# A change to a kernel

A Trainium2 kernel in Tile. Each change is traced through the code before it is run; then its result is given, and at the end why.

## The inputs

From the reference program:

~~~python
kernel_name = 'mk_xattn_ffn_d4_seqx_r8_414ad1'
~~~

The reference program's inputs, by name, type and shape:

~~~text
x: float32 [4, 256, 256]
ctx_1024: float32 [4, 512, 128]
mask_BxS2_bf1: bool [4, 512]
L0_xattn_Wq: float32 [256, 256]
L0_xattn_bq: float32 [256]
L0_xattn_Wk: float32 [128, 256]
L0_xattn_bk: float32 [256]
L0_xattn_Wv: float32 [128, 256]
L0_xattn_bv: float32 [256]
L0_xattn_Wkv_dca: float32 [128, 512]
L0_xattn_bkv_dca: float32 [512]
L0_xattn_qn_w: float32 [16]
L0_xattn_qn_b: float32 [16]
L0_xattn_kn_w: float32 [16]
L0_xattn_kn_b: float32 [16]
L0_xattn_kn_dca_w: float32 [16]
L0_xattn_kn_dca_b: float32 [16]
L0_xattn_Wo: float32 [256, 256]
L0_xattn_bo: float32 [256]
L0_ffn_A: float32 [64, 16, 256]
L0_ffn_B: float32 [64, 256, 16]
L0_ffn_W: float32 [256, 256]
L0_ffn_bias: float32 [256]
L1_xattn_Wq: float32 [256, 2048]
L1_xattn_Wk: float32 [128, 1024]
L1_xattn_Wv: float32 [128, 1024]
L1_xattn_Wo: float32 [2048, 256]
L1_ffn_gate_weight: float32 [8, 256]
L1_ffn_w_gate: float32 [8, 176, 256]
L1_ffn_w_up: float32 [8, 176, 256]
L1_ffn_w_down: float32 [8, 256, 176]
L1_ffn_sw_gate: float32 [352, 256]
L1_ffn_sw_up: float32 [352, 256]
L1_ffn_sw_down: float32 [256, 352]
L2_xattn_Wq: float32 [256, 2048]
L2_xattn_Wk: float32 [128, 1024]
L2_xattn_Wv: float32 [128, 1024]
L2_xattn_Wo: float32 [2048, 256]
L2_ffn_Wg: float32 [2, 256]
L2_ffn_W0a: float32 [512, 256]
L2_ffn_b0a: float32 [512]
L2_ffn_W0b: float32 [256, 512]
L2_ffn_b0b: float32 [256]
L2_ffn_W1a: float32 [512, 256]
L2_ffn_b1a: float32 [512]
L2_ffn_W1b: float32 [256, 512]
L2_ffn_b1b: float32 [256]
L3_xattn_Wq: float32 [256, 2048]
L3_xattn_Wk: float32 [128, 1024]
L3_xattn_Wv: float32 [128, 1024]
L3_xattn_Wo: float32 [2048, 256]
L3_ffn_W_r: float32 [256, 1]
L3_ffn_b_r: float32 [1]
L3_ffn_W1: float32 [256, 1024]
L3_ffn_b1: float32 [1024]
L3_ffn_W2: float32 [1024, 256]
L3_ffn_b2: float32 [256]
L3_ffn_position_ids: int32 [4, 512]
L3_ffn_cache_position: int32 [512]
~~~

## The kernel

This version passes the check below. Parts that the changes do not touch are left out, as marked.

~~~python
import math
from contextlib import ExitStack
import concourse.bass as bass
import concourse.tile as tile
from concourse import mybir
from concourse.masks import make_identity
from concourse._compat import with_exitstack
F32 = mybir.dt.float32
U8 = mybir.dt.uint8
I32 = mybir.dt.int32
AF = mybir.ActivationFunctionType
ALU = mybir.AluOpType
AX = mybir.AxisListType
PSUM = bass.MemoryType.PSUM
P = 128
B, S, D = 4, 256, 256
NC = S // P
# ... lines 18 to 27 left out
MOST = 20
# ... lines 29 to 37 left out
def general_path(ctx: ExitStack, tc: tile.TileContext, t, out: bass.AP):
    nc = tc.nc
    const = ctx.enter_context(tc.tile_pool(name="g_const", bufs=1))
# ... lines 41 to 43 left out
    psum = ctx.enter_context(tc.tile_pool(name="g_psum", bufs=2, space=PSUM))
    def bank(tag, shape, name):
        return psum.tile(shape, F32, tag=tag, name=name, bufs={"s": 3, "o": 1}.get(tag, 2))
    x_sb = []
# ... lines 48 to 99 left out
        after = layernorm(0, f"{name}_0")
# ... lines 101 to 138 left out
    with ExitStack() as c0:
        l0 = c0.enter_context(tc.tile_pool(name="g_l0", bufs=1))
# ... lines 141 to 324 left out
    with tc.tile_pool(name="g_maskp", bufs=1) as mp:
# ... lines 326 to 330 left out
    def attention(L, m_sb, n_sb):
        with tc.tile_pool(name=f"g_att{L}", bufs=2) as ap:
            for b, xnT in normalised(f"a{L}"):
                outs = []
# ... lines 335 to 398 left out
    with tc.tile_pool(name="g_f0", bufs=2) as fp:
# ... lines 400 to 469 left out
    with tc.tile_pool(name="g_f1", bufs=2) as fp:
# ... lines 471 to 562 left out
    with tc.tile_pool(name="g_f2", bufs=2) as fp:
# ... lines 564 to 629 left out
    slots = late.tile([P, KSEL], F32, tag="slots", name="slots")
    nc.gpsimd.iota(
        slots, pattern=[[1, KSEL]], base=1, channel_multiplier=0, allow_small_or_imprecise_dtypes=True
    )
    attention(3, *mn)
    with tc.tile_pool(name="g_f3", bufs=1) as fp:
        xns = []
        pw = bank("mm", [P, S], "pw")
        for b in range(B):
            keep = fp.tile([P, NC, D], F32, tag=f"xn{b}", name=f"xn3_{b}")
            xn, xnT = layernorm(b, f"f3_{b}", keep=keep)
            xns.append(xn)
# ... lines 642 to 733 left out
        for b in range(B):
            i, r0 = b // 2, KSEL * (b % 2)
            res = fp.tile([P, NC, D], F32, tag="res", name=f"res{b}", bufs=2)
            for c in range(NC):
# ... lines 738 to 745 left out
                nc.vector.scalar_tensor_tensor(
                    res[:, c, :], xns[b][:, c, :], left_out[:, c, b : b + 1], x_sb[b][:, c, :],
# ... lines 748 to 754 left out
def bounded_path(ctx: ExitStack, tc: tile.TileContext, t, out: bass.AP, over):
    nc = tc.nc
    const = ctx.enter_context(tc.tile_pool(name="const", bufs=1))
    small = ctx.enter_context(tc.tile_pool(name="small", bufs=4))
    lnp = ctx.enter_context(tc.tile_pool(name="lnp", bufs=2))
# ... lines 760 to 766 stand in the diff
            return banks["ring"].tile(shape, F32, tag=tag, name=name, bufs={"o": 2, "ring": 6}[tag])
        return banks["psum"].tile(shape, F32, tag=tag, name=name, bufs={"s": 4, "mm": 2}.get(tag, 1))
    x_sb = [const.tile([P, NC, D], F32, tag=f"x{b}", name=f"x_sb{b}") for b in range(B)]
    c_sb = const.tile([P, B, NK, DC], F32, tag="c_sb", name="c_sb")
    def load_x(b):
        nc.sync.dma_start(x_sb[b], t["x"][b].rearrange("(p c) d -> p c d", c=NC))
    def load_c(b):
        (nc.sync if b else nc.scalar).dma_start(c_sb[:, b], t["ctx"][b].rearrange("(k p) c -> p k c", p=P))
    def load_fw(tag, shape, parts, name, pool=None, wait=False):
        w = (pool or fwp).tile(shape, F32, tag=tag, name=name)
        for dst, src in parts(w):
            if wait:
                waiting.append((dst, src))
# ... lines 780 to 782 left out
    waiting = []
# ... lines 784 to 788 left out
    def load_waiting(n=1):
        for dst, src in waiting[:n]:
            behind(nc.sync.dma_start(dst, src), done["head"])
        del waiting[:n]
# ... lines 793 to 804 left out
    class Norm:
        def __init__(self, b, name):
# ... lines 807 to 811 left out
            for c in range(NC):
                nc.vector.bn_stats(st[:, c, :], x_sb[b][:, c, :])
# ... lines 814 to 816 left out
        def tokens(self, keep=None):
            xn = keep if keep is not None else lnp.tile([P, NC, D], F32, tag="xn", name=f"xn_{self.name}")
            for c in range(NC):
                nc.vector.tensor_scalar(
                    xn[:, c, :], x_sb[self.b][:, c, :], self.mv[:, c, 0:1], self.rstd[:, c : c + 1],
                    ALU.subtract, ALU.mult,
                )
            return xn
# ... lines 825 to 834 left out
    def layernorm(b, name, keep=None):
        xn = Norm(b, name).tokens(keep)
        return xn, layernorm_T(xn, name)
    def normalised(name):
        after = layernorm(0, f"{name}_0")
# ... lines 840 to 845 left out
    def load_raw(L, i, after=None, tiles=None):
        wq, wk, wv, wo = (t[f"L{L}_{n}"] for n in ("wqT", "wkT", "wvT", "wo"))
        h0, g0 = 4 * i, 2 * i
        if tiles is None:
            tiles = [
                rawp.tile(shape, F32, tag=f"{n}_t", name=f"{n}_{L}_{i}")
                for n, shape in (("wq", [P, 4, D]), ("wk", [P, 2, DC]), ("wv", [P, 2, DC]), ("wo", [P, 4, D]))
            ]
        wq_t, wk_t, wv_t, wo_t = tiles
        for dst, src, a, z in ((wq_t, wq, h0, 4), (wk_t, wk, g0, 2), (wv_t, wv, g0, 2), (wo_t, wo, h0, 4)):
            dma = nc.sync.dma_start(dst, src[a * P : (a + z) * P, :].rearrange("(h e) d -> e h d", e=P))
            if after:
                behind(dma, after)
        raws[L, i] = wq_t, wk_t, wv_t, wo_t
    def folding(L, m_sb, n_sb):
        for i in range(4):
            h0 = 4 * i
            if (L, i) not in raws:
                load_raw(L, i)
            wq_t, wk_t, wv_t, wo_t = raws.pop((L, i))
            for g in range(2):
# ... lines 867 to 884 left out
                pn = bank("mm" if "ring" in banks else "os"[g], [P, 2, D], f"pn_{L}_{i}_{g}")
# ... lines 886 to 897 left out
        for _ in folding(L, *mn):
            pass
        return mn
    done = {}
# ... lines 902 to 905 left out
    with tc.manual_schedule(engines={E.PE, E.Activation, E.DVE, E.Pool}):
        c0 = ExitStack()
        l0 = c0.enter_context(tc.tile_pool(name="l0", bufs=1, side="right"))
# ... lines 909 to 1052 left out
        def project_v(b, later=None):
            for k0 in range(0, NK + 1, 2):
# ... lines 1055 to 1058 left out
                def kept(k0=k0, pv=pv):
# ... lines 1060 to 1106 left out
        cols = l0.tile([P, 4, 2], F32, tag="cols", name="cols")
        def columns_of_norms():
            wide = [P, 3, 2, HD0]
# ... lines 1110 to 1151 left out
        def transposed(b, c0, wait=False):
# ... lines 1153 to 1172 left out
            else:
                k0 = (c0 - NC) * P
                dst, src = kT[:, :, k0 : k0 + 2 * P], pt.rearrange("p c q t -> p q c t")
                wide = dst.rearrange("p q (c t) -> p q c t", c=2)
# ... lines 1177 to 1213 left out
        def quotient(b, hg, po, oT):
# ... lines 1215 to 1222 left out
            nc.vector.transpose(
                z.rearrange("p f (i x) -> p f i x", i=2), rz[:, :, :, None].to_broadcast([P, NB0, 2, HD0])
# ... lines 1225 to 1231 left out
        def output0(b, chunks=range(NC)):
            for c in chunks:
# ... lines 1234 to 1244 left out
                nc.gpsimd.tensor_tensor(x_sb[b][:, c, :], x_sb[b][:, c, :], y_sb, ALU.add)
# ... lines 1246 to 1249 left out
        class Arrows:
# ... lines 1251 to 1272 left out
            def routes(self):
# ... lines 1274 to 1285 left out
                route_b = route[:, :, None].to_broadcast([P, NA, RA])
# ... lines 1287 to 1289 left out
                nc.gpsimd.tensor_tensor(sq, route_b, v[:, None, :].to_broadcast([P, NA, RA]), ALU.mult)
            def turned(self):
# ... lines 1292 to 1300 left out
            def output(self):
# ... lines 1302 to 1311 left out
                nc.gpsimd.tensor_tensor(x_sb[b][:, c, :], x_sb[b][:, c, :], ys, ALU.add)
        warm(9)
        context_T(0)
        norm = Norm(0, "a0_0")
        last_context(0)
        mq = head_sums(by_head(wq0))
        xn = norm.tokens()
# ... lines 1319 to 1343 left out
        sc0.sum(NC, NC + 2)
        ones_of_values()
        sc0.root_aside(0, NC)
        last_context(1)
        sc0.sum(NC + 2, NQK)
# ... lines 1349 to 1355 stand in the diff
        sc0.scaled(NC, NC + 2)
        transposed(0, 2)
# ... lines 1358 to 1365 stand in the diff
        def ahead(b, i):
            n = b + 1
            if n < B:
                if i == (3 if n == 1 else 5):
                    scale[n].root()
                    scale[n].scaled()
                elif i == 7 and n > 1:
                    transposed(n, 4)
        def between(b, i):
            n = b + 1
            if n == 1:
# ... lines 1377 to 1382 left out
                elif i == 1:
# ... lines 1384 to 1386 left out
                elif i == 2:
                    scale[n].sum()
                    scale[n].power()
                elif i == 5:
                    transposed(n, 0)
                    transposed(n, 2)
                elif i == 6:
                    transposed(n, 4)
            elif n < B:
# ... lines 1396 to 1399 left out
                elif i == 1:
                    project_q(n)()
                elif i == 2:
# ... lines 1403 to 1406 left out
                elif i == 3:
                    project_v(n)
                    scale[n].sum()
                elif i == 4:
                    scale[n].power()
                elif i == 6:
# ... lines 1413 to 1421 stand in the diff
                output0(b - 1, (i - i0,))
            if b == 1:
                if i == 0:
                    bias_rows()
                elif i == 1:
                    bias_columns()
                elif i == 2:
                    output_bias()
            if b == B - 1:
# ... lines 1431 to 1434 left out
                elif i == 1:
# ... lines 1436 to 1440 left out
                elif i == 2:
                    score_bound()
                elif i == 3:
# ... lines 1444 to 1448 left out
            if b == B - 1:
                if i in (0, 2, 6):
                    norms["f", i // 2] = Norm(min(i // 2, 2), f"f0_{min(i // 2, 2)}")
                if i in (1, 3, 7):
                    xns["f", i // 2] = norms["f", i // 2].tokens()
# ... lines 1454 to 1461 left out
        before = None
# ... lines 1463 to 1486 left out
        arrows[0].turned()
        arrows[0].output()
        output0(B - 1)
        c0.close()
        late = ctx.enter_context(tc.tile_pool(name="late", bufs=1))
        mnp = ctx.enter_context(tc.tile_pool(name="mnp", bufs=1))
        raw1 = first.enter_context(ExitStack())
        rawp = raw1.enter_context(tc.tile_pool(name="raw1", bufs=2))
# ... lines 1495 to 1500 left out
        for n in range(B * NC):
            if n + 2 < B * NC:
                arrows[n + 2].routes()
            if n:
                arrows[n].turned()
            if n % NC == 0:
                if n + 3 < B * NC:
                    arrows[n + 3] = Arrows(n + 3)
# ... lines 1509 to 1514 stand in the diff
                k = n // NC + 2
                if k < B:
                    xnTs["f", k] = layernorm_T(xns["f", k + (k == 2)], f"f0_{k}")
                if n == 7:
                    first_xnT = layernorm_T(xn1, "a1_0")
                    next(fold)
                arrows[n].output()
                for _ in range((0, 0, 1, 1, 2, 2, 1, 0)[n]):
                    next(fold)
                if n + 3 < B * NC:
                    arrows[n + 3] = Arrows(n + 3)
# ... lines 1526 to 1533 stand in the diff
                xns["f", 3] = norm.tokens()
            if 2 <= n < 2 + B:
                b = n - 2
                c2 = w0.tile([P, NK, DC], F32, tag="z0", name=f"c2_{b}")
                for k in range(NK):
                    nc.scalar.activation(
                        c2[:, k], c_sb[:, b, k], AF.Square, accum_out=csq[:, b * NK + k : b * NK + k + 1]
# ... lines 1541 to 1548 stand in the diff
        bm = small.tile([P, 1], F32, tag="bm", name="bm")
        nc.vector.tensor_reduce(bm[:1], pb[:1, :], AX.X, ALU.max)
        yield
        pc = bank("mm", [P, P], "pbc")
        nc.tensor.transpose(pc[: B * NK, :], csq, ident)
# ... lines 1554 to 1564 left out
    NB = S // 32 * 2
    def attention(L, m_sb, n_sb, first_xnT=None, after=None, at_end=None, chunk=None, within=None):
        with tc.tile_pool(name=f"att{L}", bufs=2) as ap:
            xnTs, xns, xxs, norms, qTs, pqs, outs, sums = {}, {}, {}, {}, {}, {}, {}, {}
# ... lines 1569 to 1572 left out
            def s_sums(eng, a11, a12, a21, a22, s1, s2, s4):
                eng.tensor_tensor(s1, a21, a22, ALU.add)
                eng.tensor_tensor(s2, s1, a11, ALU.subtract)
                eng.tensor_tensor(s4, a12, s2, ALU.subtract)
                eng.tensor_tensor(a21, a11, a21, ALU.subtract)
            def t_sums(eng, b11, b12, b21, b22, t1, t2, t4, t3=None):
                eng.tensor_tensor(t1, b12, b11, ALU.subtract)
                eng.tensor_tensor(t2, b22, t1, ALU.subtract)
                eng.tensor_tensor(t4, b21, t2, ALU.subtract)
                eng.tensor_tensor(b12 if t3 is None else t3, b22, b12, ALU.subtract)
# ... lines 1583 to 1619 left out
            def seven(of, u, tag="mm", between=None):
                ps = []
                for n, which in (("a", (1, 6, 7, 5)), ("b", (2, 3, 4))):
# ... lines 1623 to 1625 left out
                    for k, pair in enumerate(of):
                        for at, i in enumerate(which):
                            lhsT, rhs = pair[i]
# ... lines 1629 to 1632 left out
                    ps.append(p)
                return ps
            def four(w, pa, pb):
# ... lines 1636 to 1638 left out
                nc.vector.tensor_tensor(w[:, 1::2, :], w[:, 1:3, :], pa[:, 3:4, :].to_broadcast([P, 2, P]), ALU.add)
# ... lines 1640 to 1647 left out
            def heads(b, hp):
                u = f"{L}_{b}_{hp}"
                pT = ap.tile([P, NK, 2 * S], F32, tag="pT", name=f"pT{u}")
                qT = qTs.pop((b, hp)).rearrange("p i s -> p (i s)")
# ... lines 1652 to 1665 left out
                done["head"] = nc.scalar.copy(raw, po).ins
                outs[b, hp] = raw
                half = ap.tile([P, 2, 2 * S], F32, tag="half", name=f"half{u}", bufs=1 if L == 1 else 2)
                if (b, hp) == units[-1]:
                    nc.gpsimd.tensor_tensor(half[:, 0], pT[:, 0], pT[:, 1], ALU.add)
                    return half, pT
                nc.gpsimd.tensor_tensor(half, pT[:, 0:2], pT[:, 2:4], ALU.add)
                return half, None
            def summed(b, hp, half, pT):
                u = f"{L}_{b}_{hp}"
                if pT is not None:
                    nc.vector.tensor_tensor(half[:, 1], pT[:, 2], pT[:, 3], ALU.add)
                part = half[:, 0]
                nc.vector.tensor_tensor(part, half[:, 0], half[:, 1], ALU.add)
                turned = ap.tile([P, NB, 32], F32, tag="turned", name=f"turned{u}")
                nc.vector.transpose(turned.rearrange("p f i -> p (f i)"), part)
                if hp % 4 == 0:
                    sums[b, hp // 4] = ap.tile([P, 4, NB], F32, tag="sums", name=f"sums{u}")
                nc.vector.tensor_reduce(sums[b, hp // 4][:, hp % 4, :], turned, AX.X, ALU.add)
            oxs, rzs = {}, {}
            def quotients(b, quarter):
                u = f"{L}_{b}_{quarter}"
                pz = bank("t", [P, 4, NB], f"pz{u}")
                nc.tensor.matmul(
                    pz.rearrange("p i f -> p (i f)"),
                    lhsT=quad,
                    rhs=sums.pop((b, quarter)).rearrange("p i f -> p (i f)"),
                    start=True,
                    stop=True,
                )
                rz = rzs[b, quarter] = ap.tile([P, 4, NB], F32, tag="rz", name=f"rz{u}")
                nc.vector.tensor_scalar(rz, pz, 1.0e-37, None, ALU.max)
                nc.vector.reciprocal(rz, rz)
            def divided(b, hp, eng):
# ... lines 1700 to 1705 stand in the diff
            class Output:
                def __init__(self, b, quarter):
                    self.b, self.u = b, f"{L}_{b}_{quarter}"
                    self.of = [
                        products(
                            o_blocks(outs.pop((b, hp))), [oxs[b, hp][:, i, :] for i in range(3)],
# ... lines 1712 to 1717 left out
                def add(self):
                    w = ap.tile([P, 4, P], F32, tag="qT", name=f"w{self.u}", bufs=3)
                    four(w, *self.ps)
                    x = x_sb[self.b].rearrange("p c (e d) -> p (c e) d", d=P)
                    nc.vector.tensor_tensor(x, x, w, ALU.add)
            def last_output(b, chunk=None):
                for c in range(NC):
                    py = bank("s", [P, D], f"py{L}_{c}")
                    for hp in range(H // 4, H // 2):
                        for j in range(2):
                            nc.tensor.matmul(
                                py,
                                lhsT=outs[b, hp][:, j * S + c * P : j * S + (c + 1) * P],
                                rhs=n_sb[:, 2 * hp + j, :],
                                start=(hp == H // 4 and j == 0),
                                stop=(hp == H // 2 - 1 and j == 1),
                            )
                    nc.vector.tensor_tensor(x_sb[b][:, c, :], x_sb[b][:, c, :], py, ALU.add)
                    if chunk:
# ... lines 1737 to 1742 stand in the diff
                        norms[b + 1] = Norm(b + 1, f"a{L}_{b + 1}")
                    elif hp == 3:
                        xns[b + 1] = norms[b + 1].tokens()
                if n == 0:
                    first_queries(1)
                    x_sums(0)
                elif n + 1 < len(units):
# ... lines 1750 to 1756 left out
                if n:
                    summed(*units[n - 1], *half)
# ... lines 1759 to 1764 left out
                half = heads(b, hp)
                if prev and i == 0:
                    quotients(*last)
                if prev and i in (1, 2):
                    for k in (2 * i - 2, 2 * i - 1):
                        divided(last[0], h0 + k, nc.gpsimd)
# ... lines 1771 to 1777 left out
                    if last != (B - 1, 0):
                        out.products()
                        out.add()
                if after:
# ... lines 1782 to 1789 stand in the diff
            last_output(B - 1, chunk)
    NMOST = (B * S * 2 + NE * (P - 1)) // P
    NBLK = MOST
    N8 = B * NC
    FR = NE * FE
    FL = FE - P
    f1s = ExitStack()
    fx = f1s.enter_context(tc.tile_pool(name="f1x", bufs=1))
# ... lines 1798 to 1800 left out
    waiting.append((gw, t["F1_gwT"].rearrange("(d p) e -> p d e", p=P)))
# ... lines 1802 to 1845 left out
    dram = f1s.enter_context(tc.tile_pool(name="f1d", bufs=1, space=bass.MemoryType.DRAM))
    xd = dram.tile([B * S, D], F32, tag="xd", name="xd")
    yd = dram.tile([NBLK * P, D], F32, tag="yd", name="yd")
# ... lines 1849 to 1853 left out
    begins = counted("begins", [P, NBLK + 1], [[P, NBLK + 1]])
# ... lines 1855 to 1875 left out
    def chosen(b):
# ... lines 1877 to 1888 left out
        def wide(a):
            return a[:, :, None].to_broadcast([P, NC, NE])
# ... lines 1891 to 1894 left out
        nc.vector.tensor_tensor(lg, pl, wide(mx), ALU.subtract)
# ... lines 1896 to 1901 left out
        nc.vector.tensor_tensor(sc[:, :, :NE], sc[:, :, :NE], wide(sm), ALU.mult)
# ... lines 1903 to 1916 left out
        nc.vector.tensor_tensor(cw[:, cs, :], cw[:, cs, :], wide(den), ALU.mult)
    ahead1 = {}
    def beside1(b, hp):
        if b == 0:
            load_waiting(2)
        if b > 0:
            if hp == 3:
                ahead1[b] = Norm(b - 1, f"f1_{b - 1}")
            elif hp == 4:
                ahead1[b] = ahead1[b].tokens()
            elif hp == 5:
                turned1(b - 1, ahead1[b])
            elif hp == 6:
# ... lines 1930 to 1932 left out
    with tc.manual_schedule(engines={E.PE, E.Activation, E.DVE, E.Pool}):
        back = ExitStack()
        backp = back.enter_context(tc.tile_pool(name="back", bufs=4, side="right"))
        with tc.tile_pool(name="f1", bufs=2) as fp:
# ... lines 1937 to 1943 left out
            class Shared:
# ... lines 1945 to 1965 left out
                def down(self, c):
                    py = self.py[c] = bank("mm", [P, D], f"pysh{self.b}_{c}")
                    for k in range(NS + 1):
                        m = min(P, FS - k * P)
                        nc.tensor.matmul(
                            py, lhsT=self.gT[:m, k, c * P : (c + 1) * P], rhs=wds[:m, k, :],
                            start=(k == 0), stop=(k == NS),
                        )
# ... lines 1974 to 1995 left out
                slot = tile8("slot", [P, N8, NE])
# ... lines 1997 to 2018 left out
            def lists():
                sl, ws = state["sl"], state["ws"]
                wide = [P, 2, N8, NBLK + 1]
# ... lines 2022 to 2041 left out
            def listed(units, beside):
# ... lines 2043 to 2045 left out
                for n in units:
                    if n in beside:
                        shared[beside[n][0]].gate([beside[n][1]])
                    i, c = divmod(n, N8)
                    at = lp.tile([P, P], F32, tag="at", name=f"at{n}", bufs=6)
# ... lines 2051 to 2054 left out
            def indices():
                who = tile8("who", [P, NBLK], I32, fp)
                nc.vector.tensor_copy(who, state["plist"][:, 0, :])
                wslot = tile8("wslot", [P, NBLK], F32, fp)
                nc.vector.tensor_copy(wslot, state["plist"][:, 1, :])
                where = backp.tile([P, 2, N8], I32, tag="where", name="where", bufs=1)
                nc.vector.tensor_scalar(where, state["sl"], float(NBLK * P - 1), None, ALU.min)
                ge = tile8("eb", [1, NBLK, NE - 1])
                nc.vector.scalar_tensor_tensor(
                    ge, state["bb"][:1, None, 1:].to_broadcast([1, NBLK, NE - 1]), float(P),
                    begins[:1, :NBLK, None].to_broadcast([1, NBLK, NE - 1]), ALU.mult, ALU.is_le,
                )
                ebf = tile8("ebf", [1, NBLK])
                nc.vector.tensor_reduce(ebf, ge, AX.X, ALU.add)
                ebi = tile8("ebi", [1, NBLK], I32, fp)
# ... lines 2070 to 2072 left out
                nc.vector.scalar_tensor_tensor(within, used, float(NBLK), within, ALU.is_le, ALU.mult)
                state.update(who=who, wslot=wslot, where=where, ebi=ebi)
            class Block:
# ... lines 2076 to 2083 left out
                def turn_in(self):
                    pt = bank("to"[self.j % 2], [P, ND, P], f"pxg{self.j}")
                    for d in range(ND):
                        nc.tensor.transpose(pt[:, d, :], self.xg[:, d * P : (d + 1) * P], ident)
                    self.xgT = fp.tile([P, ND, P], F32, tag="xgT", name=f"xgT{self.j}", bufs=3)
                    nc.scalar.copy(self.xgT, pt)
                def weights(self):
                    j = self.j
                    self.e = nc.values_load(
                        state["ebi"][0:1, j : j + 1], engines=[E.PE, E.DVE], min_val=0, max_val=NE - 1,
                        skip_runtime_bounds_check_because="a sum of NE - 1 comparisons",
                    )
                    self.w = fp.tile([P, ND, FQ], F32, tag="we", name=f"we{j}")
                    nc.vector.tensor_copy(self.w[:, :, None, :], wr1[:, :, bass.ds(self.e, 1), :])
                    self.rows = slice(64 * (j % 2), 64 * (j % 2) + FL)
# ... lines 2099 to 2129 left out
                def store(self):
                    j = self.j
                    yr = fp.tile([P, D], F32, tag="yr", name=f"yr{j}", bufs=3)
                    done["slots"] = nc.scalar.activation(
# ... lines 2134 to 2136 left out
            class Back:
# ... lines 2138 to 2145 left out
                def add(self):
                    xc = x_sb[self.b][:, self.c, :]
                    for i in range(2):
                        nc.vector.tensor_tensor(xc, xc, self.y[:, i, :], ALU.add)
            shared = [Shared(b) for b in range(2)]
            norm = Norm(B - 1, f"f1_{B - 1}")
            shared[0].up([0, 1])
            xn = norm.tokens()
            shared[0].gate([0, 1])
            shared[0].up([2])
            turned1(B - 1, xn)
            shared[0].gate([2])
            shared[1].up([0])
            chosen(B - 1)
            shared[0].down(0)
            shared[0].down(1)
            shared[1].up([1])
            shared[1].gate([0])
            shared[0].add(0)
            shared[0].add(1)
            ranks()
            shared[1].up([2])
            shared.append(Shared(2))
            shared[2].up([0, 1])
            lists()
            listed(range(2 * N8), {4: (1, 1), 8: (1, 2), 12: (2, 0)})
            shared[1].down(0)
            indices()
            shared[1].add(0)
            listing.close()
            rawp = later.enter_context(tc.tile_pool(name="raw2", bufs=3))
            blocks = [Block(j) for j in range(NBLK)]
            for j in range(4):
                blocks[j].gather()
            shared[1].down(1)
            shared[2].gate([1])
            shared[2].up([2])
            shared[1].add(1)
            blocks[0].weights()
            shared.append(Shared(3))
            shared[3].up([0])
            shared[2].gate([2])
            shared[2].down(0)
# ... lines 2189 to 2197 stand in the diff
                    if j >= 0:
                        blocks[j + 2].weights()
                    blocks[j + 2].turn_in()
                if 0 <= j + 1 < NBLK:
                    blocks[j + 1].rise()
                if j == NBLK - 1:
                    shared[3].up([1, 2])
                if 0 <= j < NBLK:
                    blocks[j].fall()
                    if j % 2 == 0 and j + 1 < NBLK:
                        blocks[j + 1].other_rows()
                    if j % 2 or j == NBLK - 1:
                        pair = blocks[j - j % 2 : j + 1]
                        for one in pair:
                            one.last_rows()
                        for one in pair:
                            one.store()
                if j == 1:
                    mn = folded(2)
                    load_raw(
                        2, 0, done["slots"],
                        (mn[1][:, 8:12, :], mn[0][:, 1, 12:14, :], mn[0][:, 1, 14:16, :], mn[1][:, 12:16, :]),
                    )
                if j in (5, 9, 13):
                    load_raw(2, j // 4, done["slots"])
            fold = folding(2, *mn)
            backs = {}
            shared[3].gate([1, 2])
# ... lines 2226 to 2235 stand in the diff
                if n == 3:
                    norm = Norm(0, "a2_0")
                if n == 4:
                    xn = norm.tokens()
                if n in (4, 6):
# ... lines 2241 to 2244 left out
            later.close()
    f1s.close()
# ... lines 2247 to 2251 left out
    FK = F2 // P
    FA = ND * F2 + FK
    fwp = ctx.enter_context(tc.tile_pool(name="fwp", bufs=1))
# ... lines 2255 to 2279 left out
    for e in range(2):
        waiting.append((b2b[:, e, :], t[f"F2_b{e}b"].partition_broadcast(P)))
    f2s, f2r = ExitStack(), ExitStack()
    f2x = f2s.enter_context(tc.tile_pool(name="f2x", bufs=1))
    wg2 = f2x.tile([P, D, 2], F32, tag="wg2", name="wg2")
    waiting.append((wg2.rearrange("p d e -> p (d e)"), t["F2_wgT"].rearrange("d e -> (d e)").partition_broadcast(P)))
    dram2 = ctx.enter_context(tc.tile_pool(name="f2d", bufs=1, space=bass.MemoryType.DRAM))
# ... lines 2287 to 2330 left out
        slot, d = make("slot", [P, n]), make("d", [P, n])
# ... lines 2332 to 2344 left out
        at, to = tile2("at", [P, NBLK2]), tile2("to", [P, NBLK2])
# ... lines 2346 to 2349 left out
        state2.update(at=at, to=to, few=few)
# ... lines 2351 to 2362 left out
        nc.vector.tensor_scalar(sel, state2["at"][:, 3 : 3 + n], state2["rank"][1], None, ALU.is_ge)
# ... lines 2364 to 2368 left out
    def lanes2(c0, c1, make):
        n = c1 - c0
        slot = state2["rank"][0]
        wide = [P, n, NBLK2]
        ge, lt = make("ge", wide), make("lt", wide)
        nblk, ln = make("nblk", [P, n]), make("ln", [P, n])
        for w, at in ((ge, state2["at"]), (lt, state2["to"])):
# ... lines 2376 to 2380 left out
        state2.update(one=ge, end=lt, lane=ln)
    def places2(c0, c1, make, place):
        n = c1 - c0
        ge, lt, ln = state2["one"], state2["end"], state2["lane"]
        wide = [P, n, NBLK2]
# ... lines 2386 to 2389 left out
        for i, at in enumerate(ats):
# ... lines 2391 to 2395 left out
    def rows2(c0, c1, make):
        one, n = state2["one"], c1 - c0
# ... lines 2398 to 2411 left out
        some, who = tile2("some", [P, NBLK2]), tile2("who", [P, NBLK2], I32)
        nc.vector.tensor_copy(who, pl)
        nc.vector.tensor_copy(some, pl)
        state2.update(some=some, who=who)
# ... lines 2416 to 2418 left out
        nc.vector.tensor_tensor(every, pl, state2["some"], ALU.add)
        nc.vector.tensor_copy(who, every)
        state2.update(who=who)
    class Block2:
# ... lines 2423 to 2430 left out
        def turn_in(self):
            pt = bank("to"[(self.i + self.i // 5) % 2], [P, ND, P], f"pxg2_{self.i}")
            for d in range(ND):
                nc.tensor.transpose(pt[:, d, :], self.xg[:, d * P : (d + 1) * P], ident)
            self.xgT = state2["pool"].tile([P, ND, P], F32, tag="xgT", name=f"xgT2_{self.i}", bufs=3)
            nc.scalar.copy(self.xgT, pt)
        def weights(self, fp):
            if self.i < len(known2):
                e = known2[self.i]
                self.wa, self.wb, self.bb = w2a[:, e], w2b[:, e], b2b[:, e : e + 1, :]
                return
            self.none, self.some, ebi = state2["expert"][self.i]
            self.e = nc.values_load(
                ebi, engines=[E.DVE, E.Activation], min_val=0, max_val=1,
                skip_runtime_bounds_check_because="the outcome of a comparison",
            )
            self.wa = fp.tile([P, FA], F32, tag="wa", name=f"wa2_{self.i}", bufs=2)
            nc.vector.tensor_copy(self.wa[:, None, :], w2a[:, bass.ds(self.e, 1), :])
            self.bb = b2b[:, bass.ds(self.e, 1), :]
# ... lines 2450 to 2453 left out
        def rise(self):
# ... lines 2455 to 2462 left out
            nc.vector.tensor_tensor(
                self.z, ph, self.wa[:, ND * F2 :, None].to_broadcast([P, FK, P]), ALU.add
# ... lines 2465 to 2476 left out
        def fall(self, fp):
# ... lines 2478 to 2483 left out
            done["slots2"] = nc.vector.tensor_tensor(y[:, None, :], py[:, None, :], self.bb, ALU.add).ins
            nc.sync.dma_start(yd2[self.i * P : (self.i + 1) * P, :], y)
    class Back2:
# ... lines 2487 to 2493 left out
        def add(self):
            xc = x_sb[self.b][:, self.c, :]
            nc.vector.tensor_tensor(xc, xc, self.y, ALU.add)
    blocks2 = [Block2(i) for i in range(NBLK2)]
# ... lines 2498 to 2500 left out
    def beside2(b, hp):
        at = 8 * b + hp
# ... lines 2503 to 2505 left out
        if at in rows_from:
# ... lines 2507 to 2509 left out
        if at == 16:
            back.close()
            state2["pool"] = f2r.enter_context(tc.tile_pool(name="f2r", bufs=1, side="right"))
        if b == 0:
            load_waiting(1 if hp < 4 else 5)
        if b > 0:
            if hp == 3:
                ahead2[b] = Norm(b - 1, f"f2_{b - 1}")
            elif hp == 4:
                routed2(b - 1, ahead2[b].tokens())
        if b == B - 1:
# ... lines 2521 to 2524 left out
            elif hp == 6:
# ... lines 2526 to 2529 left out
            elif hp == 7:
                for i in range(2):
                    blocks2[i].gather()
# ... lines 2533 to 2539 left out
    def end2():
        blocks2[2].gather()
        nc.scalar.preload_act_table_set("gelu_and_others")
        for i in range(2):
            blocks2[i].turn_in()
            blocks2[3 + i].gather()
        blocks2[0].weights(None)
    def chunk2(c):
        if c == 0:
            blocks2[0].rise()
            blocks2[0].active(lambda n: token_tile("xn", "hb2_0"))
    with tc.manual_schedule(engines={E.PE, E.Activation, E.DVE, E.Pool}):
        attention(2, *mn, first_xnT=first_xnT, after=beside2, at_end=end2, chunk=chunk2, within=within2)
        with tc.tile_pool(name="f2", bufs=2) as fp, tc.tile_pool(name="raw3", bufs=4) as rawp:
# ... lines 2554 to 2556 left out
            def rise2(i):
                blocks2[i].rise()
                blocks2[i].active(lambda n: fp.tile([P, FK, P], F32, tag=n, name=f"{n}_{i}"))
                blocks2[i].others(fp)
# ... lines 2561 to 2563 left out
            norm = Norm(lastb, f"f2_{lastb}")
            for i in range(1, 4):
                blocks2[i].weights(fp)
            blocks2[2].turn_in()
            rise2(1)
            routed2(lastb, norm.tokens())
            blocks2[0].fall(fp)
            load_raw(3, 0, done["slots2"])
            blocks2[3].turn_in()
# ... lines 2573 to 2579 stand in the diff
            blocks2[4].turn_in()
            rise2(3)
            blocks2[2].fall(fp)
            last_lists2(tile2l)
            for i in range(5, 8):
                blocks2[i].gather()
            experts2(tile2l)
            rows2(N6, N8, tile2l)
            rise2(4)
            blocks2[4].either()
            blocks2[3].fall(fp)
            blocks2[5].weights(fp)
            next(fold)
# ... lines 2593 to 2606 stand in the diff
                if i + 1 < NBLK2:
                    rise2(i + 1)
                    if i + 2 < NBLK2:
                        blocks2[i + 2].weights(fp)
                    blocks2[i + 1].either()
                if i == 5 or i + 1 == NBLK2:
                    if i + 1 == NBLK2:
# ... lines 2614 to 2621 stand in the diff
                if i == 6:
                    xn = norm.tokens()
            f2r.close()
            back3 = f2r.enter_context(tc.tile_pool(name="back3", bufs=2, side="right"))
            for n in range(3, 8):
# ... lines 2627 to 2633 left out
    f2s.close()
# ... lines 2635 to 2655 left out
    slots = late.tile([P, KSEL], F32, tag="slots", name="slots")
    nc.gpsimd.iota(
        slots, pattern=[[1, KSEL]], base=1, channel_multiplier=0, allow_small_or_imprecise_dtypes=True
    )
    fp = ctx.enter_context(tc.tile_pool(name="f3", bufs=1))
    def tile3(n, shape):
        return fp.tile(shape, F32, tag=n, name=n)
# ... lines 2663 to 2669 left out
        return fp.tile(shape, F32, tag=n, name=f"{n}_{b}", bufs=2)
    class Router:
        def __init__(self, b, norm=True):
            self.b = b
            if norm:
                self.norm = Norm(b, f"f3_{b}")
        def tokens(self):
            self.norm.tokens(xn3[self.b])
            for c in range(NC):
                self.weight(c)
# ... lines 2680 to 2685 left out
        def weights(self):
            b = self.b
            nc.vector.tensor_scalar(wts[:, b, :], wts[:, b, :], br, None, ALU.add)
            self.diag = tile3b("diag", [P, NC, P], b)
            for c in range(NC):
                nc.vector.tensor_scalar(self.diag[:, c, :], ident, wts[:, b, c : c + 1], None, ALU.mult)
# ... lines 2692 to 2728 left out
        def rest(self):
            b = self.b
            nc.vector.tensor_scalar(left_out[:, b, :], taken3[:, b, :], -1.0, 1.0, ALU.mult, ALU.add)
            for c in range(NC):
                nc.vector.scalar_tensor_tensor(
                    x_sb[b][:, c, :], xn3[b][:, c, :], left_out[:, b, c : c + 1], x_sb[b][:, c, :],
# ... lines 2735 to 2749 left out
    class LastRouter(Router):
        def chunk(self, c):
            x = x_sb[self.b][:, c, :]
# ... lines 2753 to 2765 left out
        def tokens_of(self, c):
            mv, rstd = self.stats
            nc.vector.tensor_scalar(
                xn3[self.b][:, c, :], x_sb[self.b][:, c, :], mv[:, 0:1], rstd, ALU.subtract, ALU.mult
# ... lines 2770 to 2791 left out
    def fall3(i, k0, k1, cols=slice(0, D)):
        if k0 == 0:
            po3[i] = bank("mm", [P, D], f"po3_{i}_{cols.start}")
        for k in range(k0, k1):
            nc.tensor.matmul(
                po3[i][:, cols], lhsT=hT[:, k, i * P : (i + 1) * P], rhs=w32[:, k, cols],
                start=(k == 0), stop=(k == F3 // P - 1),
            )
    def block(i, cols=slice(0, D)):
        nc.vector.tensor_tensor(blk[:, i, cols], po3[i][:, cols], b32[:, cols], ALU.add)
    def put(i, chunks=range(NC), cols=slice(0, D), store=True):
        ps = {}
        for c in chunks:
            for b in (2 * i + 1, 2 * i):
                r = slice(KSEL * (b % 2), KSEL * (b % 2 + 1))
                py = ps[b, c] = bank("s", [P, D], f"py3_{b}_{c}_{cols.start}")
                nc.tensor.matmul(py[:, cols], lhsT=pickT[r, i, c, :], rhs=blk[r, i, cols], start=True, stop=True)
        for b in (2 * i + 1, 2 * i):
            for c in chunks:
# ... lines 2811 to 2817 stand in the diff
        at = 8 * b + hp
        if at == 0:
            backs[2].add()
            backs[3].add()
        if at in rows_from:
# ... lines 2823 to 2825 left out
        if at == 16:
            f2r.close()
# ... lines 2828 to 2831 left out
        if b > 0:
            if hp == 3:
                routers[b - 1] = Router(b - 1)
            elif hp == 4:
                routers[b - 1].tokens()
                routers[b - 1].weights()
            elif hp == 5:
                routers[b - 1].spread()
            elif hp == 6:
                routers[b - 1].places()
        if b > 1:
            if hp == 1:
                routers[b - 2].gathered()
            elif hp == 2:
# ... lines 2846 to 2848 left out
    with tc.manual_schedule(engines={E.PE, E.Activation, E.DVE, E.Pool}):
        pr = bank("t", [P, ND, P], "pwr")
        nc.vector.memset(ones_s, 1.0)
        for d in range(ND):
            wide = tile3b("diag", [P, NC, P], f"wr{d}")
            nc.vector.tensor_copy(wide[:, 0, :], wr[:, d : d + 1].to_broadcast([P, P]))
            nc.tensor.matmul(pr[:, d, :], lhsT=wide[:, 0, :], rhs=ident, start=True, stop=True)
        nc.vector.tensor_copy(wrb, pr.rearrange("p d q -> p (d q)"))
        last = LastRouter(B - 1, norm=False)
# ... lines 2858 to 2862 left out
        f3t = ctx.enter_context(tc.tile_pool(name="f3t", bufs=1))
# ... lines 2864 to 2866 left out
        last.weights()
# ... lines 2868 to 2874 left out
        put(0, [0], store=False)
        rise3(range(NK3), 2 * KSEL, 4 * KSEL)
        routers[2].rest()
        last.rest()
        put(0, [1])
        a, z = slice(0, P), slice(P, D)
# ... lines 2881 to 2887 stand in the diff
        )
        block(1, z)
        put(1, cols=z)
    return again
def tile_cross_attention_blocks(tc: tile.TileContext, t, out: bass.AP):
    nc = tc.nc
    with tc.tile_pool(name="over", bufs=1) as pool:
# ... lines 2895 to 2898 left out
def _laid_out(a, np):
    cat, T = np.concatenate, np.transpose
    d = {
        "x": a["x"],
        "ctx": a["ctx_1024"],
# ... lines 2904 to 2936 left out
    for L in (1, 2, 3):
# ... lines 2938 to 2958 left out
~~~

## The check

Each version is built for the chip and then run in the instruction-level simulator with its race detector on. The run must end, and the outputs must be finite and agree with the reference within bounds. A version can fail by a data race, a semaphore race, a deadlock, NaN or inf, wrong values, a read of memory that it has not written, or a refusal by the build. The simulator fills memory that was never written with NaN and refuses most reads of bytes that still belong to an earlier tile. Tile gives a tile its slot at its first write; tiles of one tag take their slots in the order in which the code first writes them, while other ready work may be reordered; a deadlock over slots is found when the kernel is built. The race detector takes semaphore waits and drains, with what follows from them, as order. Queue order serves between TensorE's matmuls and transposes, except in the row-tile case below; on another engine it does not order a compute instruction's write after an earlier compute instruction's read, whatever the distance. It also counts as data races, when nothing orders them, two engines on one PSUM bank and 32-partition quadrant, reads included; two matmuls from different row tiles of one tiling mode into one bank and quadrant; and two Pool instructions in which different Q7 cores both read or both write the same 16 partitions, the cores being counted from each operand's start partition. A wait on an engine's compute instruction covers its earlier compute instructions. Most reads of SBUF or PSUM bytes last written under another tensor's name are refused, padding included.

## Change 1, to the kernel above

~~~diff
--- before.py
+++ after.py
@@ -760,7 +760,8 @@
     first = ctx.enter_context(ExitStack())
     f0w = first.enter_context(tc.tile_pool(name="f0w", bufs=1, side="right"))
     w0 = first.enter_context(tc.tile_pool(name="w0", bufs=2, side="right"))
-    banks = {"ring": first.enter_context(tc.tile_pool(name="ring", bufs=6, space=PSUM))}
+    ring = ctx.enter_context(ExitStack())
+    banks = {"ring": ring.enter_context(tc.tile_pool(name="ring", bufs=6, space=PSUM))}
     def bank(tag, shape, name):
         if "ring" in banks:
             tag = tag if tag == "o" else "ring"
@@ -1349,7 +1350,8 @@
         sc0.power(NC, NQK)
         kept = []
         project_v(0, kept)
-        kept.pop(0)()
+        for one in kept[:2]:
+            one()
         sc0.scaled(0, NC)
         second = transposed(0, 0, True)
         sc0.root(NC, NQK)
@@ -1358,8 +1360,7 @@
         sc0.scaled(NC + 2, NQK)
         second()
         transposed(0, 4)
-        for one in kept:
-            one()
+        kept[2]()
         norm = Norm(1, "a0_1")
         first_xn = norm.tokens()
         scale, norms, xns, arrows, oTs = {}, {}, {1: first_xn}, {}, {}
@@ -1413,9 +1414,9 @@
                     transposed(n, 0)
                     transposed(n, 2)
             if n + 1 < B:
-                if i == 5:
+                if i == (5 if n == 1 else 6):
                     norms[n + 1] = Norm(n + 1, f"a0_{n + 1}")
-                elif i == 6:
+                elif i == (6 if n == 1 else 7):
                     xns[n + 1] = norms[n + 1].tokens()
             i0 = 4 if b == B - 1 else 6
             if b > 0 and i in (i0, i0 + 1):
@@ -1509,6 +1510,8 @@
                     arrows[n + 3].vectors()
                 for _ in range((0, 0, 1, 1, 2, 2, 1, 1)[n]):
                     next(fold)
+                if n == 6:
+                    xn1 = norm.tokens()
                 if n:
                     arrows[n].output()
             else:
@@ -1526,8 +1529,6 @@
                     arrows[n + 3].vectors()
             if n == 5:
                 norm = Norm(0, "a1_0")
-            if n == 6:
-                xn1 = norm.tokens()
             if n == 0:
                 norm = Norm(3, "f0_3")
             if n == 1:
@@ -1541,8 +1542,6 @@
                     )
         next(fold, None)
     first.close()
-    del banks["ring"]
-    banks["psum"] = ctx.enter_context(tc.tile_pool(name="psum", bufs=2, space=PSUM))
     def bound():
         pb = bank("mm", [P, 3 * H], "pbm")
         nc.tensor.matmul(pb[:1, :], lhsT=ident_sum, rhs=msq.rearrange("p l h -> p (l h)"), start=True, stop=True)
@@ -1700,6 +1699,9 @@
                 wide = ap.tile([P, NB, 32], F32, tag="turned", name=f"wide{L}_{b}_{hp}")
                 nc.vector.transpose(wide, rzs[b, hp // 4][:, hp % 4, :, None].to_broadcast([P, NB, 32]))
                 eng.tensor_tensor(outs[b, hp], outs[b, hp], wide.rearrange("p f i -> p (f i)"), ALU.mult)
+            def divided_half(k, wide, c, eng):
+                o = outs[B - 1, 4 + k].rearrange("p (h c s) -> p c h s", h=2, c=NC)
+                eng.tensor_tensor(o[:, c], o[:, c], wide[:, c], ALU.mult)
             def o_sums(b, hp, eng):
                 ox = oxs[b, hp] = ap.tile([P, 3, P], F32, tag="ox", name=f"ox{L}_{b}_{hp}", bufs=5)
                 s_sums(eng, *o_blocks(outs[b, hp]), *(ox[:, k, :] for k in range(3)))
@@ -1737,6 +1739,10 @@
                         chunk(c)
             xnTs[0] = first_xnT if first_xnT is not None else layernorm(0, f"a{L}_0")[1]
             first_queries(0)
+            if "ring" in banks:
+                del banks["ring"]
+                ring.close()
+                banks["psum"] = ctx.enter_context(tc.tile_pool(name="psum", bufs=2, space=PSUM))
             for n, (b, hp) in enumerate(units):
                 if b + 1 < B:
                     if hp == 1:
@@ -1782,8 +1788,21 @@
                     after(b, hp)
             summed(*units[-1], *half)
             out.products(lambda: quotients(B - 1, 1))
+            widths = []
+            for k in range(0, 4, 2):
+                if k:
+                    pair = ap.tile([P, 2, NB, 32], F32, tag="half", name=f"wide{L}", bufs=1 if L == 1 else 2)
+                for j in range(2):
+                    if k:
+                        wide = pair[:, j]
+                    else:
+                        wide = ap.tile([P, NB, 32], F32, tag="turned", name=f"wide{L}_{j}")
+                    nc.vector.transpose(wide, rzs[B - 1, 1][:, k + j, :, None].to_broadcast([P, NB, 32]))
+                    widths.append(wide.rearrange("p f i -> p (f i)").rearrange("p (h c s) -> p c h s", h=2, c=NC))
+                divided_half(k, widths[k], 0, nc.gpsimd)
+                divided_half(k + 1, widths[k + 1], 0, nc.vector)
             for k in range(4):
-                divided(B - 1, 4 + k, nc.vector if k % 2 else nc.gpsimd)
+                divided_half(k, widths[k], 1, nc.vector if k % 2 else nc.gpsimd)
             out.add()
             if at_end:
                 at_end()
@@ -2189,9 +2208,10 @@
             shared[3].gate([0])
             blocks[1].weights()
             shared[2].add(0)
+            blocks[0].turn_in()
             shared[2].down(1)
             shared[2].add(1)
-            for j in range(-2, NBLK + 1):
+            for j in range(-1, NBLK + 1):
                 if j + 2 < NBLK:
                     if j + 2 >= 4:
                         blocks[j + 2].gather()
@@ -2226,10 +2246,12 @@
             nc.scalar.preload_act_table_set("exp_and_others")
             for n in range(NC):
                 backs[n] = Back(n)
+            shared[3].down(0)
             for n in range(N8):
                 next(fold)
                 if n < NC:
-                    shared[3].down(n)
+                    if n:
+                        shared[3].down(n)
                     shared[3].add(n)
                 if 2 <= n < 2 + NC:
                     backs[n - 2].add()
@@ -2573,7 +2595,6 @@
             rise2(2)
             blocks2[4].weights(fp)
             blocks2[1].fall(fp)
-            load_raw(3, 1, done["slots2"])
             ranks2(N6, N8, tile2l)
             lanes2(N6, N8, tile2l)
             places2(N6, N8, tile2l, lambda b: fp.tile([P, NC, P], F32, tag="at", name="at2_l", bufs=1))
@@ -2593,14 +2614,14 @@
             blocks2[5].turn_in()
             blocks2[8].gather()
             blocks2[6].turn_in()
+            blocks2[6].weights(fp)
             blocks2[4].fall(fp)
-            load_raw(3, 2, done["slots2"])
+            load_raw(3, 1, done["slots2"])
             for n in range(NC):
                 backs[n] = Back2(n, fp)
             for i in range(5, NBLK2):
                 if i == 5:
                     rise2(5)
-                    blocks2[6].weights(fp)
                     blocks2[5].either()
                 if i + 2 < NBLK2:
                     blocks2[i + 2].turn_in()
@@ -2614,8 +2635,9 @@
                         nc.scalar.preload_act_table_set("exp_and_others")
                     next(fold)
                 blocks2[i].fall(fp)
+                if i in (5, 6):
+                    load_raw(3, i - 3, done["slots2"])
                 if i == 5:
-                    load_raw(3, 3, done["slots2"])
                     for n in range(NC):
                         backs[n].add()
                     norm = Norm(0, "a3_0")
@@ -2811,7 +2833,9 @@
                 xc = x_sb[b][:, c, cols]
                 nc.vector.scalar_tensor_tensor(xc, ps[b, c][:, cols], wts[:, b, c : c + 1], xc, ALU.mult, ALU.add)
             if store:
-                (nc.scalar if i else nc.sync).dma_start(out[b].rearrange("(p c) d -> p c d", c=NC), x_sb[b])
+                (nc.scalar if i and not b % 2 else nc.sync).dma_start(
+                    out[b].rearrange("(p c) d -> p c d", c=NC)[:, :, cols], x_sb[b][:, :, cols]
+                )
     routers = {}
     bounds = bound()
     def beside3(b, hp):
@@ -2881,7 +2905,7 @@
         fall3(1, 0, NK3, a)
         block(1, a)
         fall3(1, 0, 4, z)
-        put(1, cols=a, store=False)
+        put(1, cols=a)
         fall3(1, 4, NK3, z)
         again = nc.values_load(
             over[0:1, 0:1], min_val=0, max_val=1, skip_runtime_bounds_check_because="it is written as 0 or 1"
~~~

### Trace

1. The hunks in order.
   - `ring` gets its own ExitStack.
   - `kept` closures run as two and then one, instead of one and then two.
   - For n=2, `Norm` and `tokens` move from i=5/6 to i=6/7.
   - `xn1 = norm.tokens()` moves earlier within trip n=6.
   - The swap from ring to psum moves into `attention`, after `first_queries(0)`.
   - `divided_half` is added, and the last four quotients run by halves (tags "turned" and "half").
   - `blocks[0].turn_in()` is peeled out of the block loop.
   - `shared[3].down(0)` is hoisted above the first fold step.
   - `load_raw(3, 1..3)` are delayed, and `blocks2[6].weights` moves earlier.
   - `put` stores by columns.

2. PSUM pools. Does the ring survive until used, and does psum fit afterwards? `bank` picks on `"ring" in banks`. The ring's tags are "o" with 2 and "ring" with 6: 8 banks, the whole of PSUM. `ring.close()` comes before psum is opened, so the two never coexist. On later calls of `attention` the key is gone and the block is skipped. `first.close()` no longer frees PSUM, but nothing printed opens another PSUM pool before the swap. The new psum tiles wait for releases of the ring tiles, which depend on all of their accessors.

3. Could a ring tile be read after the close? `pqs` exists and the body of `first_queries` is left out. What is printed: `heads(b, 0)` takes `qTs.pop((b, hp))`, an SBUF operand, and the first trip calls `first_queries(1)` before it. Whether unit 0's PSUM product is copied inside `first_queries(0)` is on unseen lines; no printed line reads such a product later. The suspicion stays open but has no support.

4. `kept`. NK is 4, from the four `pT` slices, so `range(0, NK + 1, 2)` gives k0=0, 2, 4: three closures. `kept[:2]` runs 0 and 1, and `kept[2]` runs the last. All three run once, and the second frees its ring tile earlier than before.

5. Norm moves. For b=0, n=1 the trips stay 5 and 6. For b=1, n=2, Norm(3) is made at i=6 and tokens at i=7; for b=2, n=3, `n + 1 < B` is false. The new `xns[3]` is ready before b=2 starts, where `project_q(n)` runs at i=1. `norm` for `xn1` is made at n=5; n=6 is even, so it lands in the `n % NC == 0` branch; the use `layernorm_T(xn1, ...)` is at n=7. `arrows[6].output()` adds into batch 3, not x_sb[0], so the moved read sees the same values.

6. `divided_half`, indices. `outs` is [P, 512]; `"p (h c s) -> p c h s"` with h=2, c=2 gives s=128, and column h*256+c*128+s. `last_output` reads `j * S + c * P`, the same columns. `wide` has NB=16 blocks of 32 = 512 columns, the same flat order and the same rearrangement. The rz index is k+j over 0..3 at [B-1, 1], which equals `hp % 4` for hp 4..7. Each of four heads gets c=0 once (two calls for k=0, two for k=2) and c=1 once in the second loop: eight products, none twice.

7. Slots there. "turned" has 2 buffers, and the tile of the last `summed` is read by its `tensor_reduce` before. Wides 0 and 1 take both, live to the second loop, and no third is written. For k=2, `pair` is [P, 2, 16, 32], 4 KiB per partition, the size of `half`. In layer 1 "half" has one slot; its last holder is the final unit's half, whose last reader, the transpose of `part`, was issued in `summed(*units[-1], *half)` above. So the slot frees without any later instruction. Would Pool and DVE conflict on `outs`? They work on different heads; the transpose-to-multiply order is a Tile dependency. Operands are SBUF, so Pool's lack of PSUM access does not matter; all start at one partition, so no Q7 cores cross. `rzs` is written by the lambda in `out.products` before the first transpose.

8. Peeled block. At the old j=-2 only `blocks[0].turn_in()` applied: j+2=0 is under 4, j is negative, j+1=-1 is below 0. The new loop starts at -1, so block 1 follows. `blocks[0].gather()` is well earlier. It takes bank "t" and `xgT` with 3 buffers; no double call.

9. `shared[3].down(0)` before the first `next(fold)`. It holds one "mm" bank of two until `add(0)`, after the fold step. A hang would need a fold step to hold two "mm" banks at once. The printed `pn` uses "os"[g] once ring is gone; the lines at 867 to 884 are left out, but even one "mm" bank per step fits beside it. Then `if n:` leaves down(1) for n=1 only; each chunk is done once. `gate([1, 2])` comes before it.

10. Layer 3 weights. raw3 has 4 buffers and four loads: index 0 early, 1 after `blocks2[4].fall`, 2 at i=5, 3 at i=6. `folding` yields by g in the passing structure; the printed steps are one before the loop and one at i=5, covering index 0. The last trip's step needs index 1, already loaded. A fold that came too soon would load for itself through `if (L, i) not in raws`. `i - 3` gives 2 and 3. NBLK2 is at least 9, so i=6 exists.

11. `blocks2[6].weights` earlier. `experts2(tile2l)` precedes it, so `state2["expert"][6]` exists. "wa" has 2 slots: block 5 and block 6; block 7 comes after `rise2(6)`, by when the printed reader of 5, `rise2(5)`, is issued. Were block 4 also a holder, its rise is issued already.

12. Stores. `put(0, [1])` stores all columns of batches 0 and 1 after both chunks. `put(1, cols=a)` stores columns 0..127 and `put(1, cols=z)` 128..255, each after both chunk updates of that batch. Batch 3 goes on sync, batch 2 on scalar. The later write of z columns touches other bytes than the a store reads, and two stores reach disjoint DRAM columns, so completion order does not matter. The Trainium skill says DMAs on one queue are not ordered in completion; nothing here relies on that.

13. Weighing: no fault was reached. The riskiest new access is the write of `pair` into layer 1's single "half" slot, closed by `summed(*units[-1], *half)` above it; the ring handover rests on unseen lines but shows no late reader. The forecast is that the version runs through and agrees with the reference.

Verdict before the run: it passes the check (chance of passing: 80 in 100).

### Result

The version passed the check. It also gave the right result on a Trainium2 chip.

## Why change 1 passed

A near version deadlocked:

~~~text
DeadlockException: Deadlock detected!
Tile wide1_2_4569 (needed by I-4570, InstStreamTranspose from kernel.py::1795) is waiting for a slot of tag 'half' of pool 'att1' (bufs=1); all of that tag's slots are held by wide1_0_4564.
If the tiles on a line above must be live at the same time, raise bufs= for their tag or give some of them another tag.
  line 2976, in kernel: with _tile.TileContext(nc) as tc:
~~~

From that version to this one:

~~~diff
--- before.py
+++ after.py
@@ -1791,10 +1791,13 @@
             widths = []
             for k in range(0, 4, 2):
-                wide = ap.tile([P, 2, NB, 32], F32, tag="half", name=f"wide{L}_{k}", bufs=1 if L == 1 else 2)
+                if k:
+                    pair = ap.tile([P, 2, NB, 32], F32, tag="half", name=f"wide{L}", bufs=1 if L == 1 else 2)
                 for j in range(2):
-                    nc.vector.transpose(
-                        wide[:, j], rzs[B - 1, 1][:, k + j, :, None].to_broadcast([P, NB, 32])
-                    )
-                    widths.append(wide[:, j].rearrange("p f i -> p (f i)").rearrange("p (h c s) -> p c h s", h=2, c=NC))
+                    if k:
+                        wide = pair[:, j]
+                    else:
+                        wide = ap.tile([P, NB, 32], F32, tag="turned", name=f"wide{L}_{j}")
+                    nc.vector.transpose(wide, rzs[B - 1, 1][:, k + j, :, None].to_broadcast([P, NB, 32]))
+                    widths.append(wide.rearrange("p f i -> p (f i)").rearrange("p (h c s) -> p c h s", h=2, c=NC))
                 divided_half(k, widths[k], 0, nc.gpsimd)
                 divided_half(k + 1, widths[k + 1], 0, nc.vector)
~~~

The tightest place is the last four quotients in layer 1, where "half" is requested with `bufs=1 if L == 1 else 2`. Each entry of `widths` is read twice: by `divided_half(k, widths[k], 0, ...)` or `divided_half(k + 1, ...)` in the first loop, and by `divided_half(k, widths[k], 1, ...)` after that loop ends. So all four widths stay live until the second loop.

The near version took a "half" tile at k=0 and another at k=2. The message says `wide1_2_4569`, needed by a transpose, waits for tag 'half' of pool 'att1' (bufs=1), held by `wide1_0_4564`. That holder's c=1 readers come later in the code than the k=2 transpose, and `tc.manual_schedule` keeps DVE's and Pool's instructions in the order of the code, so the slot cannot free.

Here `if k:` requests `pair` once, and k=0 takes `tag="turned"`, in a pool opened with `bufs=2`. Demand is two of two "turned" slots and one of one "half" slot. The earlier holders are released by code above: `summed(*units[-1], *half)` issues the last transpose of `part` and the `tensor_reduce` of `turned`.

The deciding rule, that tiles of one tag share `bufs` slots and a slot frees only after all readers, comes from the message and the code. The near version's failure in the build gave no program. This version passed on a chip.

The trace in hindsight. Step 7 decided it: "Wides 0 and 1 take both, live to the second loop, and no third is written" matches two "turned" slots, and `pair` at 2 × 16 × 32 × 4 = 4096 bytes takes the single "half" slot. It also named the release by `summed(*units[-1], *half)`, and the near message agrees with it: there `wide1_0_4564`, not the final unit's `half`, held the single "half" slot.

Steps 3, 9, 10 and 11 rested on left-out lines: the body of `first_queries`, the banks of a fold step, the yields of `folding`, and the users of `wa`. Step 7 also took for granted that `out.products` calls its lambda. The pass settles the doubts as to slots and values for this build; it does not show those lines.

To carry over. When a loop is split under `tc.manual_schedule`, with the engines concerned listed, so that tiles made in a first loop are read again in a second, count all of them live together per tag, at the smallest `bufs` any layer uses, here `bufs=1 if L == 1 else 2`.
